# A change to a kernel

A Trainium2 kernel in raw Bass. Each change is traced through the code before it is run; then its result is given, and at the end why.

## The inputs

From the reference program:

~~~python
kernel_name = 'mk_seq_preln_d1_jaxref_r4_3fe075'
~~~

The reference program's inputs, by name, type and shape:

~~~text
L0_attn_inputs: float32 [16, 512, 256]
L0_attn_W_qkv: float32 [256, 4096]
L0_attn_W_out: float32 [2048, 256]
L0_ffn_U1: float32 [256, 64]
L0_ffn_V1: float32 [64, 1024]
L0_ffn_b1: float32 [1024]
L0_ffn_U2: float32 [1024, 64]
L0_ffn_V2: float32 [64, 256]
L0_ffn_b2: float32 [256]
~~~

## The kernel

This version passes the check below. Parts that the changes do not touch are left out, as marked.

~~~python
from contextlib import ExitStack
import concourse.bass as bass
from concourse import mybir
F32 = mybir.dt.float32
F16 = mybir.dt.float16
BF16 = mybir.dt.bfloat16
ALU = mybir.AluOpType
ACT = mybir.ActivationFunctionType
P = 128
D = 256
DC = D // P
S = 512
T = S // P
HD = 64
KV = 16
QD = 2 * KV * HD
KD = KV * HD
FF = 1024
FC = FF // P
RANK = 64
RING = 8
SEG = 5
AUG = 10
AUG0, MAX0 = 64, 96
ATT = 7
EPS = 1e-5
W_SCALE, WO_SCALE, FFN_SCALE = 16.0, 32.0, 8.0
Q_OUT = 1.0 / (W_SCALE * 8.0)
KV_OUT = 1.0 / W_SCALE
# ... lines 30 to 32 left out
P_AT = {(h, kt): (n, off) for n, blocks in enumerate(SCORE_BLOCKS) for h, kt, off, _ in blocks}
MAX_BLOCKS = [[(0, 3, 0)], [(0, 2, 0), (0, 0, 384)], [(0, 1, 0), (1, 1, 256)],
              [(1, 3, 0)], [(1, 2, 0), (1, 0, 384)]]
K_DMAS, Q_DMAS = 6, 4
# ... lines 37 to 42 stand in the diff
LN1_AT = {(9 + t, 3): t for t in range(T)}
RSTD2_AT = {(9 + t, 0): t for t in range(T)}
LN2_AT = {(9 + t, 2): t for t in range(T)}
LN2_T_AT = {(9 + t, 3): t for t in range(T)}
# ... lines 47 to 93 left out
PROJ = {use: k % BANKS for k, use in enumerate(projection_order())}
MULTIPLES = (1, 2, 4, 8, 16, 32, 64, 80, 128, 192)
FREE = 1
FIRST, MID, LAST, TAIL = "first", "mid", "last", "tail"
# ... lines 98 to 116 left out
def out_before(i, s):
    kv = s - ATT - 1
    return 16 * i + (kv - OUT_RING) // OUT_GROUP * OUT_GROUP + OUT_GROUP
def out_in(mode, s):
    return mode in (FIRST, MID) if s >= OUT_LAG else mode in (MID, LAST)
def in_stage(mode, s, lag):
    return s >= lag if mode == FIRST else s < lag if mode == LAST else mode == MID
def layer(nc, x, w_qkv, w_out, u1, v1, b1, u2, v2, b2, k_aug, q_aug, ident_d, ident_b_d, causal_d, out):
    B = x.shape[0]
    ctx = ExitStack()
    with ctx:
# ... lines 128 to 131 left out
        def sem(name):
            return ctx.enter_context(nc.semaphore(name))
        wqkv = [sb(f"wqkv_{p}", [P, DC, QD + 2 * KD], F16) for p in ("hi", "lo")]
        wo = [sb(f"wo_{p}", [P, KV, D], F16) for p in ("hi", "lo")]
        u1s = [sb(f"u1_{p}", [P, DC, RANK], F16) for p in ("hi", "lo")]
        v1s = [sb(f"v1_{p}", [P, FF], F16) for p in ("hi", "lo")]
        v2s = [sb(f"v2_{p}", [P, D], F16) for p in ("hi", "lo")]
        u2s = sb("u2_hi_lo", [P, FC, 2 * RANK], F16)
        b1c = sb("b1_cols", [P, FC], F32)
        b2b = sb("b2_rows", [P, D], F32)
        ident = sb("ident", [P, P], F32)
        ident_b = sb("ident_bf16", [P, P], BF16)
        causal = sb("causal", [P, S], BF16)
        nhalf = sb("nhalf", [P, T], F32)
        qab = sb("q_operands", [P, 2, RING, 2, S], F16)
        qa, qb = qab[:, 0, :, :, :], qab[:, 1, :, :, :]
        qs = [sb(f"q_pair_{p}", [P, 2, S], F16) for p in ("hi", "lo")]
        ks = [sb(f"k_pair_{p}", [P, S], F16) for p in ("hi", "lo")]
        ka = sb("k_lo_hi", [P, RING, S], F16)
        kb = sb("k_hi_aug", [P, RING, S], F16)
        v_hi = sb("v_hi_one", [P, T, KV, HD + 1], F16)
        v_lo = sb("v_lo", [P, T, KV, HD], F16)
        p_f = sb("p_f32", [P, 3, 512], F32)
        p_hi = sb("p_hi", [P, 2, SEG, 512], F16)
        p_lo = sb("p_lo", [P, 2, SEG, 512], F16)
        o_f = sb("o_f32", [P, 2, T, 2 * HD], F32)
        o_hl = sb("o_hi_lo", [P, 2, 2, S], F16)
        rden = sb("rden", [P, 2, T], F32)
        ot = sb("o_t", [P, OUT_RING, 2, S], F16)
        ot_half = [ot[:, half * OUT_RING // 2:(half + 1) * OUT_RING // 2, :, :] for half in range(2)]
        staged_wo = [o.rearrange("p r a b -> p (r a b)").bitcast(F32).rearrange("p (c n) -> p c n", n=D) for o in ot_half]
        mcol = sb("row_max", [P, 2, 8, T], F32)
        mt = [sb(f"neg_max_t_{p}", [8 * T, P], F16) for p in ("hi", "lo")]
        xt = sb("x_rows", [P, T, D], F32)
        xnt = [sb(f"xn_t_{p}", [P, DC, S], F16) for p in ("hi", "lo")]
# ... lines 167 to 171 left out
        xacc = sb("x_acc", [P, T, D], F32)
        x2 = sb("x2_rows", [P, T, D], F32)
# ... lines 174 to 177 left out
        x2nt = [sb(f"x2n_t_{p}", [P, DC, P], F16) for p in ("hi", "lo")]
        pp = sb("ffn_p_hi_lo", [P, S], F16)
        h_f = sb("h_f32", [P, 2, S], F32)
        q_sum = sb("ffn_q_sum", [P, S], F32)
        x2n = h_f[:, 0, 0:D]
        h_hi = sb("h_hi", [P, 2, S], F16)
        h_lo = sb("h_lo", [P, 2, S], F16)
        qf_hi, qf_lo = h_hi[:, 0, :], h_lo[:, 0, :]
        score_bank = [psum("scores0"), psum("scores1")]
# ... lines 187 to 195 stand in the diff
        kaug_in = [sem(f"kaug_in{r}") for r in range(RING // 2)]
        m_in = [sem("m_in0"), sem("m_in1")]
        ot_in = [sem("ot_in0"), sem("ot_in1")]
        pe_scores, pe_max, pe_av, pe_m = sem("pe_scores"), sem("pe_max"), sem("pe_av"), sem("pe_m")
        pe_ln1, pe_ln2, pe_q, pe_k, pe_v = sem("pe_ln1"), sem("pe_ln2"), sem("pe_q"), sem("pe_k"), sem("pe_v")
        pe_op, pe_pp, pe_h, pe_u2, pe_y = sem("pe_op"), sem("pe_pp"), sem("pe_h"), sem("pe_u2"), sem("pe_y")
        hi_q, hi_k, hi_v, hi_o, hi_m = sem("hi_q"), sem("hi_k"), sem("hi_v"), sem("hi_o"), sem("hi_m")
        hi_ln1, hi_ln2, hi_pp, hi_qf = sem("hi_ln1"), sem("hi_ln2"), sem("hi_pp"), sem("hi_qf")
        exp_done, hi_p, lo_p = sem("exp_done"), sem("hi_p"), sem("lo_p")
        gelu_done, hi_h, lo_h = sem("gelu_done"), sem("hi_h"), sem("lo_h")
        u_acc = sem("ffn_q_sum_done")
        max_done, lo_q, lo_k, lo_v, lo_o, lo_m = sem("max_done"), sem("lo_q"), sem("lo_k"), sem("lo_v"), sem("lo_o"), sem("lo_m")
        lo_ln1, lo_ln2, lo_pp, lo_qf = sem("lo_ln1"), sem("lo_ln2"), sem("lo_pp"), sem("lo_qf")
        recip_done, o_done, y_done, b2_done = sem("recip_done"), sem("o_done"), sem("y_done"), sem("b2_done")
        st1, ag1, ve1, rs1, xn_done = sem("ln1_stats"), sem("ln1_aggr"), sem("ln1_veps"), sem("ln1_rstd"), sem("ln1_done")
        nm1 = sem("ln1_neg_mean_rstd")
# ... lines 212 to 217 stand in the diff
            if not count.regs:
                return count.value()
            if not count.plus:
                return count.regs[count.times]
            count.regs["eng"].reg_add(count.regs["target"], count.regs[count.times], count.plus)
            return count.regs["target"]
        def max_place(s, n):
            return max_bank[(SEG * s + n) % 2], 2
        def iterations(name, eng, body):
            body(Count(0), FIRST)
# ... lines 228 to 234 left out
            return 0 <= ffn_batch(i, s).value() < B
        def x_src(b):
            return x[b].rearrange("(t p) d -> p t d", p=P)
# ... lines 238 to 271 stand in the diff
                            if SEG * (i * KV + s - 7) > 0:
                                sp.wait_ge(pe_scores, at(SEG * (i * KV + s - 7)))
                            sp.dma_start(kb[AUG0:AUG0 + AUG, r0:r0 + 2, :],
                                         k_aug[:, s - 1:s + 1, :]).then_inc(kaug_in[r0 // 2], 16)
                            sp.wait_ge(hi_k, at(i * (KV // 2) + (s + 1) // 2))
                            for j in range(2):
                                mine = ks[0][j * HD:(j + 1) * HD, :]
                                sp.dma_start(kb[0:HD, r0 + j, :], mine).then_inc(kdup_in[r0 // 2], 16)
                                sp.dma_start(ka[HD:P, r0 + j, :], mine).then_inc(kdup_in[r0 // 2], 16)
                            sp.wait_ge(lo_k, at(i * (KV // 2) + (s + 1) // 2))
                            for j in range(2):
                                sp.dma_start(ka[0:HD, r0 + j, :], ks[1][j * HD:(j + 1) * HD, :]).then_inc(kdup_in[r0 // 2], 16)
                    if in_stage(mode, s, ATT + 2):
                        slot, kv = (s - 1) % 2, (s - ATT - 2) % KV
                        sp.wait_ge(lo_o, at(g - ATT - 1))
                        sp.sem_inc(gate, 1)
                        sp.dma_start_transpose(ot[:, kv % OUT_RING, :, :].rearrange("p a (t q) -> p (a t) q", q=P),
                                               o_hl[:, slot, :, :].rearrange("p a q -> p (a q)")).then_inc(ot_in[slot], 16)
                    if s % 4 == 2 and in_stage(mode, s, 6):
                        gr = i * 4 + (s - 6) // 4
                        sp.wait_ge(lo_m, at(gr + 1))
                        r0 = (s - 6) % RING
                        for part in range(2):
                            sp.dma_start(qb[MAX0 + part:MAX0 + part + 1, r0:r0 + 4, :, :].rearrange("o a b (t q) -> o (a b t) q", q=P),
# ... lines 296 to 301 stand in the diff
                        sp.wait_ge(hi_q, at(g + 1))
                        for h in range(2):
                            mine = qs[0][h * HD:(h + 1) * HD, s % 2, :]
                            sp.dma_start(qab[0:HD, :, r, h, :], mine.unsqueeze(1).to_broadcast([HD, 2, S])).then_inc(qdup_in[r], 16)
                        sp.wait_ge(lo_q, at(g + 1))
                        for h in range(2):
                            sp.dma_start(qa[HD:P, r, h, :], qs[1][h * HD:(h + 1) * HD, s % 2, :]).then_inc(qdup_in[r], 16)
                    if s in range(OUT_LAG - 2, OUT_LAG + 2) and mode in (FIRST, MID):
                        t = s - (OUT_LAG - 2)
# ... lines 311 to 313 left out
                    if s == X_LOAD and mode in (FIRST, MID):
                        sp.wait_ge(pe_ln1, at(2 * (i + 1)))
                        sp.dma_start(xt[:, :, :], x_src((i + 1).value() % B)).then_inc(x_in, 16)
# ... lines 317 to 322 left out
            sp.wait_ge(x_in, 16 * (B + 1))
        @block.tensor
        def _(pe):
# ... lines 326 to 331 left out
            def split_mm(out_ap, lhs, rhs, first=True, last=True):
                mm(out_ap, lhs[1], rhs[0], first, False)
                mm(out_ap, lhs[0], rhs[1], False, False)
                return mm(out_ap, lhs[0], rhs[0], False, last)
            pe.wait_ge(ident_in, 16)
            def transpose_x(b, pair):
                bank = proj_bank[PROJ["x", pair]]
                if pair == 0:
                    pe.wait_ge(xn_done, at(T * (b + 1)))
                for c in range(DC):
                    for t in range(2):
                        col = (c * 2 + t) * P
                        last = nc.tensor.transpose(bank[:, col:col + P], xt[:, 2 * pair + t, c * P:(c + 1) * P], ident[:, :])
                last.then_inc(pe_ln1, 1)
# ... lines 346 to 352 stand in the diff
                    if b in proj_free:
                        read, times = proj_free[b]
                        pe.wait_ge(read, at(times))
                    proj_free[b] = (semaphore, count)
                    return proj_bank[b]
                def scores(s, n):
                    a = i * KV + s - ATT
                    r = (s - ATT) % RING
# ... lines 361 to 367 left out
                    for h, kt, off, width in SCORE_BLOCKS[n]:
                        keys = slice(kt * P, (kt + 1) * P)
                        o = bank[:, off:off + width]
                        mm(o, ka[:, r, keys], qa[:, r, h, kt * P:S], True, False)
                        mm(o[:, 0:P], causal[:, S - P:S], ident_b[:, :], False, False)
                        last = mm(o, kb[:, r, keys], qb[:, r, h, kt * P:S], False, True)
                    last.then_inc(pe_scores, 1)
                def max_scores(s, n):
                    g = i * KV + s - 2
                    r = (s - 2) % RING
# ... lines 378 to 383 stand in the diff
                    bank, back = max_place(s, n)
                    if SEG * g + n + 1 - back > 0:
                        pe.wait_ge(max_done, at(SEG * g + n + 1 - back))
                    for h, qt, off in MAX_BLOCKS[n]:
                        width = (qt + 1) * P
                        last = mm(bank[:, off:off + width], qb[0:MAX0, r, h, qt * P:(qt + 1) * P],
                                  kb[0:MAX0, r, 0:width], True, True)
                    last.then_inc(pe_max, 1)
# ... lines 392 to 397 left out
                def attend(s, h):
                    a = i * KV + s - ATT - 1
                    kv, slot = (s - ATT - 1) % KV, (s - 1) % 2
                    if h == 0:
                        pe.wait_ge(lo_p, at(SEG * (a + 1)))
                        if kv % 8 == 0:
                            pe.wait_ge(lo_v, at(i * 8 + (4 if kv == 0 else 0)))
# ... lines 405 to 407 left out
                    for qt in range(T):
                        for kt in range(qt + 1):
                            n, off = P_AT[h, kt]
                            cols = slice(off + (qt - kt) * P, off + (qt - kt + 1) * P)
                            o = o_bank[:, qt * (HD + 1):(qt + 1) * (HD + 1)]
                            mm(o, p_lo[:, slot, n, cols], v_hi[:, kt, kv, :], kt == 0, False)
# ... lines 414 to 420 stand in the diff
                    last.then_inc(semaphore, 1)
                def project_v(s):
# ... lines 423 to 428 stand in the diff
                    last.then_inc(pe_v, 1)
                def project_out(s):
                    group, t = out_use(s)
                    bank = next_proj(("out", s), acc_done, 16 * i + s - OUT_LAG + 1)
                    if t == 0:
                        for slot in range(2):
                            pe.wait_ge(ot_in[slot], at(16 * (8 * i + (s - OUT_LAG) // 2 + 2)))
                    for k in range(OUT_GROUP):
                        kv = OUT_GROUP * group + k
                        last = split_mm(bank[:, 0:D], [ot[:, kv % OUT_RING, part, t * P:(t + 1) * P] for part in range(2)],
                                        [w[:, kv, :] for w in wo], k == 0, k == OUT_GROUP - 1)
                    last.then_inc(pe_op, 1)
                def transpose_x2(t):
# ... lines 442 to 444 left out
                    for c in range(DC):
                        last = nc.tensor.transpose(bank[:, c * P:(c + 1) * P], x2n[:, c * P:(c + 1) * P], ident[:, :])
                    last.then_inc(pe_ln2, 1)
                def ffn_p(t):
# ... lines 449 to 451 left out
                    for c in range(DC):
                        last = split_mm(bank[0:RANK, 0:P], [w[:, c, :] for w in u1s],
                                        [v[:, c, :] for v in x2nt], c == 0, c == DC - 1)
                    last.then_inc(pe_pp, 1)
                def ffn_h(f, pair):
                    for c in (2 * pair, 2 * pair + 1):
# ... lines 458 to 460 left out
                        mm(bank[:, :], v1s[1][:, c * P:(c + 1) * P], pp[:, :], True, False)
                        mm(bank[:, :], v1s[0][:, c * P:(c + 1) * P], pp[:, :], False, True).then_inc(pe_h, 1)
                def ffn_u2(f, pair):
                    bank = next_proj(("u", pair), u_acc, f * 4 + pair + 1)
                    for c in (2 * pair, 2 * pair + 1):
                        pe.wait_ge(hi_h, at(f * FC + c + 1))
                        mm(bank[:, :], u2s[:, c, :], h_hi[:, c % 2, :], c % 2 == 0, False)
                        pe.wait_ge(lo_h, at(f * FC + c + 1 + FREE))
                        mm(bank[:, :], u2s[:, c, :], h_lo[:, c % 2, :], False, c % 2 == 1).then_inc(pe_u2, 1)
                def ffn_y(f, pair):
# ... lines 471 to 473 left out
                    for t in range(2):
                        tok = slice((2 * pair + t) * P, (2 * pair + t + 1) * P)
                        last = split_mm(bank[:, t * D:(t + 1) * D], [qf_hi[:, tok], qf_lo[:, tok]],
                                        [v[:, :] for v in v2s])
                    last.then_inc(pe_y, 1)
# ... lines 479 to 489 stand in the diff
                        if (s, n) in H_PAIRS and ffn_in(i, s):
                            ffn_h(ffn_batch(i, s), H_PAIRS[s, n])
                        if n == MAX_SEG and s % 4 == 2 and in_stage(mode, s, 6):
# ... lines 493 to 495 left out
                        if (s, n) in X_PAIRS and mode in (FIRST, MID):
# ... lines 497 to 499 left out
                        if n == K_SEG and s % 2 == 1 and mode in (FIRST, MID):
# ... lines 501 to 504 left out
                        if n == q_segment(s) and mode in (FIRST, MID):
# ... lines 506 to 510 left out
                        if (s, n) in LN2_T_AT and mode != FIRST:
                            transpose_x2(LN2_T_AT[s, n])
                        if n == V_SEG and s % 8 < 4 and mode in (FIRST, MID):
                            project_v(s)
                        if (s, n) in U1_AT and mode != FIRST:
# ... lines 516 to 519 left out
                        if (s, n) in U2_PAIRS and ffn_in(i, s):
                            ffn_u2(ffn_batch(i, s), U2_PAIRS[s, n])
            iterations("pe", pe, body)
        @block.scalar
# ... lines 524 to 551 stand in the diff
                def exponentiate(s, n):
                    count = SEG * (i * KV + s - ATT) + n
                    act.wait_ge(pe_scores, at(count + 1))
                    back = 2 if s == 0 and n < 2 else 3
# ... lines 556 to 559 left out
                def high_p(s, n):
# ... lines 561 to 566 left out
                    copy(p_hi[:, s % 2, n, :], p_f[:, k % 3, :]).then_inc(hi_p, 1)
                def high_k(s):
                    act.wait_ge(pe_k, at(i * (KV // 2) + (s + 1) // 2))
                    landed = K_DMAS * 16 * (2 * i + (s - 3) // RING + 1)
                    if landed > 0:
                        act.wait_ge(kdup_in[(s - 3) % RING // 2], at(landed))
                    copy(ks[0][:, :], proj("k", s)[:, :], KV_OUT).then_inc(hi_k, 1)
                def high_q(s):
                    g = i * KV + s
                    act.wait_ge(pe_q, at(g + 1))
                    landed = Q_DMAS * 16 * (2 * i + (s - 2) // RING + 1)
                    if landed > 0:
                        act.wait_ge(qdup_in[(s - 2) % RING], at(landed))
                    copy(qs[0][:, s % 2, :], proj("q", s)[:, :], Q_OUT).then_inc(hi_q, 1)
                for s in steps(mode):
# ... lines 582 to 588 stand in the diff
                            high_p(s, n - 1)
                        if n == 0 and in_stage(mode, s, ATT + 1):
                            if s > 0:
                                high_p(s - 1, SEG - 1)
                            else:
                                a = i * KV - ATT - 1
                                act.wait_ge(exp_done, at(SEG * (a + 1)))
                                copy(p_hi[:, 1, SEG - 1, :], p_f[:, (SEG * KV - 1) % 3, :]).then_inc(hi_p, 1)
                        if in_stage(mode, s, ATT):
                            exponentiate(s, n)
                        if n == MAX_SEG and s % 4 == 2 and in_stage(mode, s, 6):
# ... lines 600 to 604 left out
                            copy(mt[0][:, :], proj("max", s)[0:8 * T, 0:P], -1.0).then_inc(hi_m, 1)
                        if n == O_SEG and in_stage(mode, s, ATT + 1):
                            a, slot = g - ATT - 1, s % 2
                            landed = 16 * (8 * i + (s - ATT - 1) // 2)
                            if landed > 0:
                                act.wait_ge(ot_in[slot], at(landed))
# ... lines 611 to 614 left out
                            copy(o_hl[:, slot, 0, :], o_f[:, slot, :, :].rearrange("p t c -> p (t c)")).then_inc(hi_o, 1)
                        if (s, n) in X_PAIRS and mode in (FIRST, MID):
# ... lines 617 to 619 left out
                        if n == K_SEG and s % 2 == 1 and mode in (FIRST, MID):
                            high_k(s)
                        if (s, n) in LN1_AT and mode in (FIRST, MID):
# ... lines 623 to 625 left out
                            nc.scalar.activation(xt[:, t, :], xt[:, t, :], ACT.Identity, bias=nmr[:, t:t + 1],
                                                 scale=rstd[:, t:t + 1]).then_inc(xn_done, 1)
                        if mode != FIRST:
                            if (s, n) in LN2_T_AT:
# ... lines 630 to 632 left out
                                copy(x2nt[0][:, :, :], proj("ln2", LN2_T_AT[s, n])[:, 0:D].rearrange("p (c q) -> p c q", c=DC)).then_inc(hi_ln2, 1)
                        if ffn_in(i, s):
                            f = ffn_batch(i, s)
                            if (s, n) in H_PAIRS:
                                for c in (2 * H_PAIRS[s, n], 2 * H_PAIRS[s, n] + 1):
                                    act.wait_ge(pe_h, at(f * FC + c + 1 + FREE))
                                    act.wait_ge(lo_h, at(f * FC + max(c - 1, 0) + FREE))
                                    nc.scalar.activation(h_f[:, c % 2, :], proj("h", c)[:, :], ACT.Gelu_apprx_tanh,
                                                         bias=b1c[:, c:c + 1], scale=1.0 / FFN_SCALE).then_inc(gelu_done, 1)
                            if (s, n) == QF_AT:
                                act.wait_ge(u_acc, at((f + 1) * 4))
                                copy(qf_hi, q_sum[:, :], 1.0 / FFN_SCALE).then_inc(hi_qf, 1)
                        if n == V_SEG and s % 8 < 4 and mode in (FIRST, MID):
                            t, half = s % 8, s // 8
                            act.wait_ge(pe_v, at(i * 8 + half * 4 + t + 1))
                            if 2 * (i * KV + (0 if half else -8)) > 0:
                                act.wait_ge(pe_av, at(2 * (i * KV + (0 if half else -8))))
                            copy(v_hi[:, t, half * 8:(half + 1) * 8, 0:HD],
                                 proj("v", s)[:, :].rearrange("p (k d) -> p k d", d=HD), KV_OUT).then_inc(hi_v, 1)
                        if (s, n) in U1_AT and mode != FIRST:
# ... lines 653 to 656 left out
                            copy(pp[0:RANK, t * P:(t + 1) * P], proj("p", t)[0:RANK, 0:P], 1.0 / FFN_SCALE).then_inc(hi_pp, 1)
            iterations("act", act, body)
        @block.vector
        def _(dve):
            def low(out_ap, bank, high, scale):
                return nc.vector.scalar_tensor_tensor(out=out_ap, in0=bank, scalar=scale, in1=high,
                                                      op0=ALU.mult, op1=ALU.subtract)
            def ln1_first():
                dve.wait_ge(x_in, 16)
                for t in range(T):
                    nc.vector.bn_stats(bst[:, t, :], xt[:, t, :]).then_inc(st1, 1)
                dve.wait_ge(st1, T)
                dve.sem_inc(gate, 1)
                for t in range(T):
# ... lines 671 to 706 stand in the diff
                low(xnt[1][:, :, cols], proj_bank[PROJ["x", pair]][:, :].rearrange("p (c q) -> p c q", c=DC),
# ... lines 708 to 714 stand in the diff
                def maxima(s, n):
                    g = i * KV + s - 2
                    if n == 0 and (s - 2) % 4 == 0:
                        if i * 4 + (s - 2) // 4 - 1 > 0:
# ... lines 719 to 721 left out
                    for h, qt, off in MAX_BLOCKS[n]:
                        bank = max_place(s, n)[0][:, off:off + (qt + 1) * P]
                        col = 2 * ((s - 2) % 4) + h
                        last = nc.vector.tensor_tensor_reduce(
                            out=bank, in0=bank, in1=causal[:, (T - 1 - qt) * P:S], scale=1.0, scalar=-3e38,
                            op0=ALU.add, op1=ALU.max, accum_out=mcol[:, (s - 2) // 4 % 2, col, qt:qt + 1])
                    last.then_inc(max_done, 1)
                def add_out(to, s, of):
                    t = out_use(s)[1]
                    nc.vector.scalar_tensor_tensor(out=to[:, t, :], in0=proj("out", s)[:, 0:D], scalar=1.0 / WO_SCALE,
                                                   in1=of[:, t, :], op0=ALU.mult, op1=ALU.add).then_inc(acc_done, 1)
                def normalise(s, h):
                    a = i * KV + s - ATT - 1
                    dve.wait_ge(pe_av, at(2 * a + h + 1))
                    o = o_bank[:, 0:T * (HD + 1)].rearrange("p (t c) -> p t c", t=T)
                    nc.vector.reciprocal(rden[:, h, :], o[:, :, HD]).then_inc(recip_done, 1)
                    if h == 0:
                        if a > 1:
                            dve.wait_ge(lo_o, at(a - 1))
                    dve.wait_ge(recip_done, at(2 * a + h + 1))
                    nc.vector.tensor_tensor(o_f[:, (s - ATT - 1) % 2, :, h * HD:(h + 1) * HD], o[:, :, 0:HD],
                                            rden[:, h, :].unsqueeze(2).to_broadcast([P, T, HD]),
# ... lines 744 to 749 stand in the diff
                            u = (i - 1) * 4 + t
                            dve.wait_ge(rs2, at(u + 1))
                            if t == 0:
                                dve.wait_ge(lo_h, at((i - 1) * FC + FREE))
                            dve.wait_ge(pe_ln2, at(u + FREE))
                            nc.vector.tensor_scalar(x2n[:, :], x2[:, t, :], agg2[:, t, 0:1], rstd2[:, t:t + 1],
                                                    ALU.subtract, ALU.mult).then_inc(x2n_done, 1)
                        if n == MAX_SEG and s % 4 == 2 and in_stage(mode, s, 6):
                            dve.wait_ge(hi_m, at(i * 4 + (s - 6) // 4 + 1))
                            low(mt[1][:, :], proj("max", s)[0:8 * T, 0:P], mt[0][:, :], -1.0).then_inc(lo_m, 1)
# ... lines 760 to 762 left out
                        if segment == V_SEG and sv % 8 < 4 and mode in (FIRST, MID):
                            t, half = sv % 8, sv // 8
                            heads = slice(half * 8, (half + 1) * 8)
                            dve.wait_ge(hi_v, at(i * 8 + half * 4 + t + 1))
                            low(v_lo[:, t, heads, :], proj("v", sv)[:, :].rearrange("p (k d) -> p k d", d=HD),
                                v_hi[:, t, heads, 0:HD], KV_OUT).then_inc(lo_v, 1)
                        if n == K_SEG + k_lag(s) and s % 2 == 1 and mode in (FIRST, MID):
                            dve.wait_ge(hi_k, at(i * (KV // 2) + (s + 1) // 2))
                            low(ks[1][:, :], proj("k", s)[:, :], ks[0][:, :], KV_OUT).then_inc(lo_k, 1)
                        if n == q_segment(s) + q_lag(s) and mode in (FIRST, MID):
                            dve.wait_ge(hi_q, at(g + 1))
                            low(qs[1][:, s % 2, :], proj("q", s)[:, :], qs[0][:, s % 2, :], Q_OUT).then_inc(lo_q, 1)
                        if (s, n) in X_PAIRS and mode in (FIRST, MID):
                            low_x(i + 1, X_PAIRS[s, n])
                        if n == OUT_SEG and out_in(mode, s):
                            group, t = out_use(s)
                            dve.wait_ge(pe_op, at(16 * i + s - OUT_LAG + 1))
# ... lines 780 to 782 left out
                            elif group < KV // OUT_GROUP - 1:
# ... lines 784 to 788 left out
                        if mode != FIRST:
                            if n == OUT_SEG and s in range(OUT_LAG - T, OUT_LAG):
                                t = out_use(s)[1]
                                u = (i - 1) * 4 + t
                                dve.wait_ge(acc_done, at(16 * i + s - OUT_LAG + 1))
# ... lines 794 to 804 left out
                        if ffn_in(i, s):
                            f = ffn_batch(i, s)
                            if (s, n) in SPLIT_PAIRS:
                                pair = SPLIT_PAIRS[s, n]
                                for c in (2 * pair, 2 * pair + 1):
# ... lines 810 to 812 left out
                                    elif c == 0:
                                        dve.wait_ge(pe_y, at(2 * f + FREE))
                                    nc.vector.tensor_copy(h_hi[:, c % 2, :], h_f[:, c % 2, :]).then_inc(hi_h, 1)
                            if (s, n) == QF_AT:
                                dve.wait_ge(hi_qf, at(f + 1))
                                low(qf_lo, q_sum[:, :], qf_hi, 1.0 / FFN_SCALE).then_inc(lo_qf, 1)
                            if (s, n) == Y_AT:
                                for pair in range(2):
# ... lines 821 to 823 left out
                                    rows = x2[:, 2 * pair:2 * pair + 2, :]
                                    nc.vector.scalar_tensor_tensor(out=rows, in0=proj("y", pair)[:, :].rearrange("p (t d) -> p t d", d=D),
                                                                   scalar=1.0 / FFN_SCALE, in1=rows, op0=ALU.mult,
# ... lines 827 to 839 left out
                        if mode in (FIRST, MID):
                            if (s, n) in ST1_AT:
                                t = ST1_AT[s, n]
                                if t == 0:
                                    dve.wait_ge(x_in, at(16 * (i + 2)))
# ... lines 845 to 853 left out
                            if (s, n) == NMR1_AT:
                                dve.wait_ge(rs1, at(i + 2))
                                nc.vector.scalar_tensor_tensor(out=nmr[:, :], in0=agg[:, :, 0], scalar=-1.0, in1=rstd[:, :],
                                                               op0=ALU.mult, op1=ALU.mult).then_inc(nm1, 1)
                        if (s, n) in U1_AT and mode != FIRST:
                            t = U1_AT[s, n]
# ... lines 860 to 884 stand in the diff
                    nc.gpsimd.tensor_tensor(p_lo[:, slot, n, :], p_f[:, k % 3, :], p_hi[:, slot, n, :],
                                            ALU.subtract).then_inc(lo_p, 1)
                for s in steps(mode):
                    for n in range(SEG):
# ... lines 889 to 892 left out
                        if n == 0 and in_stage(mode, s, ATT + 2):
                            slot = (s - ATT - 2) % 2
                            pool.wait_ge(hi_o, at(i * KV + s - ATT - 1))
                            nc.gpsimd.tensor_tensor(o_hl[:, slot, 1, :], o_f[:, slot, :, :].rearrange("p t c -> p (t c)"),
                                                    o_hl[:, slot, 0, :], ALU.subtract).then_inc(lo_o, 1)
                        if (s, n) == RS1_AT and mode in (FIRST, MID):
                            power1(i + 1)
                        if mode != FIRST:
                            if (s, n) in RSTD2_AT:
                                t = RSTD2_AT[s, n]
                                pool.wait_ge(ve2, at((i - 1) * 4 + t + 1))
                                nc.gpsimd.tensor_tensor(rstd2[:, t:t + 1], veps2[:, t:t + 1], nhalf[:, 0:1],
                                                        ALU.pow).then_inc(rs2, 1)
                            if before(s, n, 1) in LN2_AT:
                                t = LN2_AT[before(s, n, 1)]
                                pool.wait_ge(x2n_done, at((i - 1) * 4 + t + 1))
                                nc.gpsimd.tensor_tensor(x2[:, t, :], x2[:, t, :], b2b[:, :], ALU.add).then_inc(b2_done, 1)
                        if (s, n) in SPLIT_PAIRS and ffn_in(i, s):
                            f, pair = ffn_batch(i, s), SPLIT_PAIRS[s, n]
                            for c in (2 * pair, 2 * pair + 1):
                                    pool.wait_ge(hi_h, at(f * FC + c + 1))
                                    nc.gpsimd.tensor_tensor(h_lo[:, c % 2, :], h_f[:, c % 2, :], h_hi[:, c % 2, :],
                                                            ALU.subtract).then_inc(lo_h, 1)
            pool.wait_ge(const_in, 64)
# ... lines 917 to 919 left out
def constants():
# ... lines 921 to 925 left out
    pos = np.arange(S, dtype=np.float64)
    sk = (s1 + s2)[:, None] * pos[None, :]
    parts = []
    for _ in range(3):
        part = sk.astype(np.float16).astype(np.float64)
        parts.append(part)
        sk = sk - part
    k_aug = np.zeros((AUG, KV, S), np.float16)
    q_aug = np.zeros((AUG, RING, 2, S), np.float16)
    for h in range(2):
        rows = [parts[0][h::2], np.broadcast_to(-s1[h::2, None], (KV, S)), parts[1][h::2],
# ... lines 937 to 941 left out
    causal = np.zeros((P, S), np.float32)
    causal[:, S - P:] = np.where(np.arange(P)[None, :] > np.arange(P)[:, None], np.float32(-1e30), np.float32(0))
    return k_aug, q_aug.reshape(AUG, RING * 2 * S), ident, causal
def kernel(**inputs):
# ... lines 946 to 952 left out
    k_aug, q_aug, ident, causal = constants()
# ... lines 954 to 964 left out
~~~

## The check

Each version is built for the chip and then run in the instruction-level simulator with its race detector on. The run must end, and the outputs must be finite and agree with the reference within bounds. A version can fail by a data race, a semaphore race, a deadlock, NaN or inf, wrong values, a read of memory that it has not written, or a refusal by the build. The simulator fills memory that was never written with NaN and refuses most reads of bytes that still belong to an earlier tile.

## Change 1, to the kernel above

~~~diff
--- before.py
+++ after.py
@@ -37,6 +37,11 @@
 MAX_SEG, K_SEG, V_SEG, O_SEG = 2, 0, 4, 4
 OUT_RING, OUT_GROUP, OUT_LAG, OUT_SEG = 8, 4, 12, 4
 X_LOAD = 1
+W_COLS = 512
+W_ORDER = (0, 6, 4, 1, 2, 3, 5, 7)
+DVE_PARTS = 4
+W_AT = {(0, 0): 4, (1, 3): 5, (2, 3): 6, (3, 3): 7}
+SMALL_AT, WO_AT = (4, 3), {(5, 3): 0, (6, 3): 1}
 ST1_AT = {(4 + t, 2): t for t in range(T)}
 AG1_AT = {(4 + t, 3): t for t in range(T)}
 VE1_AT, RS1_AT, NMR1_AT = (7, 4), (8, 2), (8, 4)
@@ -187,9 +192,13 @@
         max_bank = [psum("max_scores0"), psum("max_scores1")]
         o_bank = psum("o_acc")
         proj_bank = [psum(f"proj{b}") for b in range(BANKS)]
-        w_in = [sem(f"w_in{n}") for n in range(4)]
-        ident_in, const_in, split_hi, split_done, set_done = sem("ident_in"), sem("const_in"), sem("split_hi"), sem("split_done"), sem("set_done")
-        zeroed, qaug_in, x_in, k_rows = sem("zeroed"), sem("qaug_in"), sem("x_in"), sem("k_rows_set")
+        w_in = [sem(f"w_in{n}") for n in range(len(W_ORDER))]
+        wo_in, small_in = [sem("wo_in0"), sem("wo_in1")], sem("small_in")
+        ident_in, const_in, nhalf_set, set_done = sem("ident_in"), sem("const_in"), sem("nhalf_set"), sem("set_done")
+        w_hi, wo_hi, small_hi = sem("w_hi"), sem("wo_hi"), sem("small_hi")
+        w_lo, w_lo_pool, wo_lo = sem("w_lo"), sem("w_lo_pool"), sem("wo_lo")
+        qaug_in = [sem(f"qaug_in{r}") for r in range(RING)]
+        zeroed, x_in, k_rows = sem("zeroed"), sem("x_in"), sem("k_rows_set")
         xres_in, y_out = [sem(f"xres_in{t}") for t in range(T)], sem("y_out")
         qdup_in = [sem(f"qdup_in{r}") for r in range(RING)]
         kdup_in = [sem(f"kdup_in{r}") for r in range(RING // 2)]
@@ -212,6 +221,13 @@
         acc_done, st2, ag2, ve2, rs2, x2n_done = sem("acc_done"), sem("ln2_stats"), sem("ln2_aggr"), sem("ln2_veps"), sem("ln2_rstd"), sem("ln2_done")
         gate = sem("gate")
         block = ctx.enter_context(nc.Block())
+        def staged_w(c, part):
+            slot = qab[:, c, W_ORDER[part], :, :]
+            return slot.rearrange("p a b -> p (a b)").bitcast(F32)
+        def w_cols(part):
+            return slice(W_ORDER[part] * W_COLS, (W_ORDER[part] + 1) * W_COLS)
+        def w_low_done(part):
+            return (w_lo, part + 1) if part < DVE_PARTS else (w_lo_pool, part - DVE_PARTS + 1)
         def at(count):
             if not isinstance(count, Count):
                 return count
@@ -238,34 +254,38 @@
         @block.sync
         def _(sp):
             sp.sem_inc(y_out, FREE)
-            stage = [qa, qb]
             sp.dma_start(xt[:, :, :], x_src(0)).then_inc(x_in, 16)
             sp.dma_start(ident[:, :], ident_d).then_inc(ident_in, 16)
-            for c in range(DC):
-                sp.dma_start(stage[c][:, :, :, :].rearrange("p a b c -> p (a b c)").bitcast(F32),
-                             w_qkv[c * P:(c + 1) * P, :]).then_inc(w_in[c], 16)
-            for half in range(2):
-                sp.dma_start(staged_wo[half],
-                             w_out[half * KV // 2 * P:(half + 1) * KV // 2 * P, :].rearrange("(c p) n -> p c n", p=P)).then_inc(w_in[2], 16)
+            for part in range(len(W_ORDER)):
+                for c in range(DC):
+                    sp.dma_start(staged_w(c, part), w_qkv[c * P:(c + 1) * P, w_cols(part)]).then_inc(w_in[part], 16)
+                if part == DVE_PARTS - 1:
+                    sp.dma_start(causal[:, :], causal_d).then_inc(const_in, 16)
+                    sp.dma_start(ident_b[:, :], ident_b_d).then_inc(const_in, 16)
+                    sp.dma_start(b1c[:, :], b1).then_inc(const_in, 16)
+                    sp.dma_start(b2b[:, :], b2.rearrange("(o d) -> o d", o=1).to_broadcast([P, D])).then_inc(const_in, 16)
             small = p_hi[:, :, :, :].rearrange("p a b c -> p (a b c)").bitcast(F32)
             for r in range(2):
                 rows = slice(r * RANK, (r + 1) * RANK)
-                sp.dma_start(small[rows, 0:FF], v1).then_inc(w_in[3], 16)
-                sp.dma_start(small[rows, 1536:1536 + D], v2).then_inc(w_in[3], 16)
+                sp.dma_start(small[rows, 0:FF], v1).then_inc(small_in, 16)
+                sp.dma_start(small[rows, 1536:1536 + D], v2).then_inc(small_in, 16)
             sp.dma_start(small[:, 1024:1536].rearrange("p (c r) -> p c r", r=RANK),
-                         u2.rearrange("(c p) r -> p c r", p=P)).then_inc(w_in[3], 16)
+                         u2.rearrange("(c p) r -> p c r", p=P)).then_inc(small_in, 16)
             sp.dma_start(small[:, 1792:1792 + DC * RANK].rearrange("p (c r) -> p c r", r=RANK),
-                         u1.rearrange("(c p) r -> p c r", p=P)).then_inc(w_in[3], 16)
-            sp.dma_start(causal[:, :], causal_d).then_inc(const_in, 16)
-            sp.dma_start(ident_b[:, :], ident_b_d).then_inc(const_in, 16)
-            sp.dma_start(b1c[:, :], b1).then_inc(const_in, 16)
-            sp.dma_start(b2b[:, :], b2.rearrange("(o d) -> o d", o=1).to_broadcast([P, D])).then_inc(const_in, 16)
-            sp.wait_ge(zeroed, 1)
-            sp.wait_ge(k_rows, 2)
-            sp.dma_start(qb[AUG0:AUG0 + AUG, :, :, :].rearrange("p a b c -> p (a b c)"), q_aug).then_inc(qaug_in, 16)
+                         u1.rearrange("(c p) r -> p c r", p=P)).then_inc(small_in, 16)
+            for half in range(2):
+                sp.dma_start(staged_wo[half],
+                             w_out[half * KV // 2 * P:(half + 1) * KV // 2 * P, :].rearrange("(c p) n -> p c n", p=P)).then_inc(wo_in[half], 16)
+            def first_use(r):
+                sp.wait_ge(*w_low_done(W_ORDER.index(r)))
+                sp.wait_ge(zeroed, W_ORDER.index(r) + 1)
+                sp.dma_start(qb[AUG0:AUG0 + AUG, r, :, :].rearrange("p b c -> p (b c)"),
+                             q_aug[:, r * 2 * S:(r + 1) * 2 * S]).then_inc(qaug_in[r], 16)
             def body(i, mode):
                 for s in steps(mode):
                     g = i * KV + s
+                    if mode == FIRST and s == 1:
+                        sp.wait_ge(k_rows, 2)
                     if mode in (FIRST, MID):
                         if s % 2 == 1:
                             r0 = (s - 1) % RING
@@ -296,6 +316,8 @@
                                          mt[part][:, :]).then_inc(m_in[(s - 6) // 4 % 2], 16)
                     if mode in (FIRST, MID):
                         r = s % RING
+                        if mode == FIRST and s < RING:
+                            first_use(r)
                         if s % 2 == 0 and SEG * (i * KV + s - 7) > 0:
                             sp.wait_ge(pe_scores, at(SEG * (i * KV + s - 7)))
                             sp.sem_inc(gate, 1)
@@ -346,7 +368,6 @@
             transpose_x(0, 0)
             transpose_x(0, 1)
             proj_free = {PROJ["x", pair]: (lo_ln1, pair + 1) for pair in range(2)}
-            pe.wait_ge(split_done, 3)
             def body(i, mode):
                 def next_proj(use, semaphore, count):
                     b = PROJ[use]
@@ -378,6 +399,8 @@
                     if n == 0:
                         use = 2 * i + (s - 2) // RING + 1
                         pe.wait_ge(qdup_in[r], at(Q_DMAS * 16 * use))
+                        if mode == FIRST and s - 2 < RING:
+                            pe.wait_ge(qaug_in[r], 16)
                         if s % 2 == 0:
                             pe.wait_ge(kdup_in[r // 2], at(K_DMAS * 16 * use))
                             pe.wait_ge(kaug_in[r // 2], at(16 * use))
@@ -414,7 +437,11 @@
                             mm(o[:, 0:HD], p_hi[:, slot, n, cols], v_lo[:, kt, kv, :], False, False)
                             last = mm(o, p_hi[:, slot, n, cols], v_hi[:, kt, kv, :], False, kt == qt)
                     last.then_inc(pe_av, 1)
+                def weights(part):
+                    if mode == FIRST:
+                        pe.wait_ge(*w_low_done(W_ORDER.index(part)))
                 def project(bank, col, semaphore):
+                    weights(col // W_COLS)
                     for c in range(DC):
                         last = split_mm(bank[:, :], [w[:, c, col:col + P] for w in wqkv],
                                         [v[:, c, :] for v in xnt], c == 0, c == DC - 1)
@@ -423,6 +450,7 @@
                     t, half = s % 8, s // 8
                     bank = next_proj(("v", s), lo_v, i * 8 + half * 4 + t + 1)
                     col = QD + KD + half * 512
+                    weights(col // W_COLS)
                     for c in range(DC):
                         last = split_mm(bank[:, :], [v[:, c, t * P:(t + 1) * P] for v in xnt],
                                         [w[:, c, col:col + 512] for w in wqkv], c == 0, c == DC - 1)
@@ -479,11 +507,12 @@
                 for s in steps(mode):
                     if mode == FIRST and s == 2:
                         pe.wait_ge(k_rows, 2)
-                        pe.wait_ge(qaug_in, 16)
                     if mode == FIRST and s == 6:
                         pe.wait_ge(const_in, 64)
                     if mode == FIRST and s == 8:
                         pe.wait_ge(set_done, 1)
+                    if mode == FIRST and s == OUT_LAG:
+                        pe.wait_ge(wo_lo, 2)
                     for n in range(SEG):
                         if in_stage(mode, s, ATT):
                             scores(s, n)
@@ -524,28 +553,33 @@
         def _(act):
             def copy(out_ap, in_ap, scale=1.0):
                 return nc.scalar.activation(out_ap, in_ap, ACT.Copy, scale=scale)
-            for c, stage in enumerate((qa, qb)):
-                act.wait_ge(w_in[c], 16)
-                src = stage[:, :, :, :].rearrange("p a b c -> p (a b c)").bitcast(F32)
-                copy(wqkv[0][:, c, :], src, W_SCALE).then_inc(split_hi, 1)
+            def high_w(part):
+                act.wait_ge(w_in[part], 16 * DC)
+                for c in range(DC):
+                    last = copy(wqkv[0][:, c, w_cols(part)], staged_w(c, part), W_SCALE)
+                    if part >= DVE_PARTS:
+                        last = copy(staged_w(c, part), staged_w(c, part), W_SCALE)
+                last.then_inc(w_hi, 1)
+            for part in range(DVE_PARTS):
+                high_w(part)
             def high_x(b, pair):
                 act.wait_ge(pe_ln1, at(2 * b + pair + 1))
                 copy(xnt[0][:, :, pair * 256:(pair + 1) * 256],
                      proj_bank[PROJ["x", pair]][:, :].rearrange("p (c q) -> p c q", c=DC)).then_inc(hi_ln1, 1)
             high_x(0, 0)
             high_x(0, 1)
-            act.wait_ge(w_in[2], 32)
-            for half in range(2):
-                last = copy(wo[0][:, half * KV // 2:(half + 1) * KV // 2, :], staged_wo[half], WO_SCALE)
-            last.then_inc(split_hi, 1)
-            act.wait_ge(w_in[3], 96)
-            small = p_hi[:, :, :, :].rearrange("p a b c -> p (a b c)").bitcast(F32)
-            copy(v1s[0][:, :], small[:, 0:FF], FFN_SCALE)
-            copy(u2s[:, :, 0:RANK], small[:, 1024:1536].rearrange("p (c r) -> p c r", r=RANK), FFN_SCALE)
-            copy(v2s[0][:, :], small[:, 1536:1536 + D], FFN_SCALE)
-            copy(u1s[0][:, :, :], small[:, 1792:1792 + DC * RANK].rearrange("p (c r) -> p c r", r=RANK),
-                 FFN_SCALE).then_inc(split_hi, 1)
-            act.wait_ge(const_in, 64)
+            def high_wo(half):
+                act.wait_ge(wo_in[half], 16)
+                copy(wo[0][:, half * KV // 2:(half + 1) * KV // 2, :], staged_wo[half], WO_SCALE)
+                copy(staged_wo[half], staged_wo[half], WO_SCALE).then_inc(wo_hi, 1)
+            def high_small():
+                act.wait_ge(small_in, 96)
+                small = p_hi[:, :, :, :].rearrange("p a b c -> p (a b c)").bitcast(F32)
+                copy(v1s[0][:, :], small[:, 0:FF], FFN_SCALE)
+                copy(u2s[:, :, 0:RANK], small[:, 1024:1536].rearrange("p (c r) -> p c r", r=RANK), FFN_SCALE)
+                copy(v2s[0][:, :], small[:, 1536:1536 + D], FFN_SCALE)
+                copy(u1s[0][:, :, :], small[:, 1792:1792 + DC * RANK].rearrange("p (c r) -> p c r", r=RANK),
+                     FFN_SCALE).then_inc(small_hi, 1)
             def body(i, mode):
                 def proj(*use):
                     return proj_bank[PROJ[use]]
@@ -582,7 +616,15 @@
                     g = i * KV + s
                     if mode == FIRST and s == ATT:
                         act.wait_ge(set_done, 1)
+                        act.wait_ge(const_in, 64)
                     for n in range(SEG):
+                        if mode == FIRST:
+                            if (s, n) in W_AT:
+                                high_w(W_AT[s, n])
+                            if (s, n) == SMALL_AT:
+                                high_small()
+                            if (s, n) in WO_AT:
+                                high_wo(WO_AT[s, n])
                         if n == q_segment(s) + 1 and mode in (FIRST, MID):
                             high_q(s)
                         if n > 0 and in_stage(mode, s, ATT):
@@ -671,36 +713,31 @@
                     nc.vector.bn_aggr(agg[:, t, :], bst[:, t, :]).then_inc(ag1, 1)
                 dve.wait_ge(ag1, T)
                 nc.vector.tensor_scalar(veps[:, :], agg[:, :, 1], EPS, None, ALU.add).then_inc(ve1, 1)
+                low_w(0)
                 dve.wait_ge(rs1, 1)
                 for t in range(T):
                     nc.vector.tensor_scalar(xt[:, t, :], xt[:, t, :], agg[:, t, 0:1], rstd[:, t:t + 1],
                                             ALU.subtract, ALU.mult).then_inc(xn_done, 1)
+            def low_w(part):
+                dve.wait_ge(w_hi, part + 1)
+                for c in range(DC):
+                    last = low(wqkv[1][:, c, w_cols(part)], staged_w(c, part), wqkv[0][:, c, w_cols(part)], W_SCALE)
+                last.then_inc(w_lo, 1)
             dve.sem_inc(y_done, FREE)
             dve.sem_inc(lo_qf, FREE)
-            nc.vector.memset(nhalf[:, :], -0.5).then_inc(split_done, 1)
+            nc.vector.memset(nhalf[:, :], -0.5).then_inc(nhalf_set, 1)
             ln1_first()
-            for c, stage in enumerate((qa, qb)):
-                dve.wait_ge(split_hi, at(c + 1))
-                src = stage[:, :, :, :].rearrange("p a b c -> p (a b c)").bitcast(F32)
-                low(wqkv[1][:, c, :], src, wqkv[0][:, c, :], W_SCALE).then_inc(split_done, 1)
+            low_w(1)
             small = p_hi[:, :, :, :].rearrange("p a b c -> p (a b c)").bitcast(F32)
-            def split_rest(s):
-                if s < 4:
-                    if s == 0:
-                        dve.wait_ge(split_hi, 3)
-                    kv = slice(s * KV // 4, (s + 1) * KV // 4)
-                    there = slice(s % 2 * KV // 4, (s % 2 + 1) * KV // 4)
-                    low(wo[1][:, kv, :], staged_wo[s // 2][:, there, :], wo[0][:, kv, :], WO_SCALE)
-                elif s == 4:
-                    dve.wait_ge(split_hi, 4)
-                    low(v1s[1][:, :], small[:, 0:FF], v1s[0][:, :], FFN_SCALE)
-                elif s == 5:
-                    low(u2s[:, :, RANK:2 * RANK], small[:, 1024:1536].rearrange("p (c r) -> p c r", r=RANK),
-                        u2s[:, :, 0:RANK], FFN_SCALE)
-                    low(v2s[1][:, :], small[:, 1536:1536 + D], v2s[0][:, :], FFN_SCALE)
-                    low(u1s[1][:, :, :], small[:, 1792:1792 + DC * RANK].rearrange("p (c r) -> p c r", r=RANK),
-                        u1s[0][:, :, :], FFN_SCALE)
-                    nc.vector.memset(v_hi[:, :, :, HD:HD + 1], 1.0).then_inc(set_done, 1)
+            def split_small():
+                dve.wait_ge(small_hi, 1)
+                low(v1s[1][:, :], small[:, 0:FF], v1s[0][:, :], FFN_SCALE)
+                low(u2s[:, :, RANK:2 * RANK], small[:, 1024:1536].rearrange("p (c r) -> p c r", r=RANK),
+                    u2s[:, :, 0:RANK], FFN_SCALE)
+                low(v2s[1][:, :], small[:, 1536:1536 + D], v2s[0][:, :], FFN_SCALE)
+                low(u1s[1][:, :, :], small[:, 1792:1792 + DC * RANK].rearrange("p (c r) -> p c r", r=RANK),
+                    u1s[0][:, :, :], FFN_SCALE)
+                nc.vector.memset(v_hi[:, :, :, HD:HD + 1], 1.0).then_inc(set_done, 1)
             def low_x(b, pair):
                 dve.wait_ge(hi_ln1, at(2 * b + pair + 1))
                 cols = slice(pair * 256, (pair + 1) * 256)
@@ -708,7 +745,8 @@
                     xnt[0][:, :, cols], 1.0).then_inc(lo_ln1, 1)
             low_x(0, 0)
             low_x(0, 1)
-            dve.wait_ge(const_in, 64)
+            for part in range(2, DVE_PARTS):
+                low_w(part)
             def body(i, mode):
                 def proj(*use):
                     return proj_bank[PROJ[use]]
@@ -744,6 +782,8 @@
                                             ALU.mult).then_inc(o_done, 1)
                 for s in steps(mode):
                     g = i * KV + s
+                    if mode == FIRST and s == 2:
+                        dve.wait_ge(const_in, 64)
                     for n in range(SEG):
                         if (s, n) in LN2_AT and mode != FIRST:
                             t = LN2_AT[s, n]
@@ -860,25 +900,39 @@
                             dve.wait_ge(hi_pp, at((i - 1) * 4 + t + 1))
                             cols = slice(t * P, (t + 1) * P)
                             low(pp[RANK:P, cols], proj("p", t)[0:RANK, 0:P], pp[0:RANK, cols], 1.0 / FFN_SCALE).then_inc(lo_pp, 1)
-                    if mode == FIRST:
-                        split_rest(s)
+                    if mode == FIRST and s == SMALL_AT[0] + 1:
+                        split_small()
             iterations("dve", dve, body)
         @block.gpsimd
         def _(pool):
             pool.sem_inc(lo_h, FREE)
-            pool.wait_ge(split_done, 1)
+            pool.wait_ge(nhalf_set, 1)
             def power1(b):
                 pool.wait_ge(ve1, at(b + 1))
                 nc.gpsimd.tensor_tensor(rstd[:, :], veps[:, :], nhalf[:, :], ALU.pow).then_inc(rs1, 1)
             power1(0)
-            pool.wait_ge(rs1, 1)
+            pool.wait_ge(xn_done, T)
             nc.gpsimd.memset(kb[HD:P, :, :].bitcast(F32), 0.0).then_inc(k_rows, 1)
             pool.wait_ge(k_rows, 1)
             nc.gpsimd.memset(kb[MAX0:MAX0 + 2, :, :], 1.0).then_inc(k_rows, 1)
             pool.wait_ge(k_rows, 2)
-            pool.wait_ge(split_done, 3)
-            nc.gpsimd.memset(qb[HD:P, :, :, :].bitcast(F32), 0.0).then_inc(zeroed, 1)
-            pool.wait_ge(zeroed, 1)
+            for part, r in enumerate(W_ORDER):
+                if part > 0:
+                    pool.wait_ge(zeroed, part)
+                if part >= DVE_PARTS:
+                    pool.wait_ge(w_hi, part + 1)
+                    for c in range(DC):
+                        last = nc.gpsimd.tensor_tensor(wqkv[1][:, c, w_cols(part)], staged_w(c, part),
+                                                       wqkv[0][:, c, w_cols(part)], ALU.subtract)
+                    last.then_inc(w_lo_pool, 1)
+                pool.wait_ge(*w_low_done(part))
+                nc.gpsimd.memset(qb[HD:P, r, :, :].bitcast(F32), 0.0).then_inc(zeroed, 1)
+            pool.wait_ge(zeroed, len(W_ORDER))
+            for half in range(2):
+                pool.wait_ge(wo_hi, half + 1)
+                rows = slice(half * KV // 2, (half + 1) * KV // 2)
+                nc.gpsimd.tensor_tensor(wo[1][:, rows, :], staged_wo[half], wo[0][:, rows, :],
+                                        ALU.subtract).then_inc(wo_lo, 1)
             def body(i, mode):
                 def low_p(count, slot, n, k):
                     pool.wait_ge(hi_p, at(count + 1))
~~~

### Trace

1. Hunks in order.
 - Constants: `W_COLS`, `W_ORDER`, `DVE_PARTS`, `W_AT`, `SMALL_AT`, `WO_AT`.
 - Semaphores: `w_in` grows to 8. `wo_in`, `small_in`, `w_hi`, `wo_hi`, `small_hi`, `w_lo`, `w_lo_pool`, `wo_lo`, `nhalf_set` and `qaug_in[8]` are new.
 - Helpers: `staged_w`, `w_cols`, `w_low_done`.
 - SP: w_qkv is staged in 8 column parts, constants are issued after part 3, and w_out goes last. `first_use(r)` is added and the `k_rows` wait moves to s=1.
 - PE: `split_done` is removed. `qaug_in[r]`, `weights(part)` and `wo_lo` waits are added.
 - ACT: `high_w`, `high_wo` and `high_small` are added, partly in the loop. The const wait moves to s=7.
 - DVE: `low_w` and `split_small` are added. The const wait moves to s=2.
 - Pool: it takes the low halves of parts 4..7 and of wo, zeroes per slot, and waits on `xn_done`.

2. Shapes. `qab[:, c, r, :, :]` holds 2*512 F16, which is 512 F32 after the bitcast, equal to `W_COLS`. Eight parts give 4096 = QD + 2*KD = 2048 + 2048. Each half of `ot` is 4*2*512 = 4096 F16 = 2048 F32 = 8 x 256, matching `wo[1][:, rows, :]`. The q_aug slice `r*2*S:(r+1)*2*S` has 1024 columns, equal to `qb[.., r, :, :]`. All agree.

3. Which part does each projection need? Q at step s uses columns in block s//4 (0..3). K at odd s uses blocks 4 and 5. V uses 3072//512 = 6 and 3584//512 = 7. With `W_ORDER = (0, 6, 4, 1, 2, 3, 5, 7)`, block 0 is part 0, 6 is 1, 4 is 2, 1 is 3, 2 is 4, 3 is 5, 5 is 6 and 7 is 7. `weights(col // W_COLS)` passes a block number and `W_ORDER.index(part)` turns it into a part, so the lookup is right. The waits become w_lo >= 1..4 or w_lo_pool >= 1..4. Each follows a wait on `w_hi`, so the high half is covered too. MID has no wait, and needs none after FIRST.

4. Arithmetic. For parts 0..3, DVE computes staged*16 - hi. For parts 4..7, ACT first writes hi = f16(16w), then rescales staging in place, and Pool subtracts hi from the scaled value. Could DVE see rescaled data and multiply twice? The rescale sits behind `if part >= DVE_PARTS`, and DVE runs only parts 0..3. For wo only Pool makes the low half, from scaled data. Powers of two keep the F32 values exact, so the numbers match the old ones.

5. ACT in place: the first copy reads staging and the second writes it, with no wait between. This is a write after a read on one engine. The Trainium skill's tensor engine page calls ACT strict FIFO, and the second copy reads only what DMA wrote, so no value depends on an uncompleted ACT write. The `w_hi` increment rides on the last copy, behind the earlier ones in that FIFO.

6. Semaphore totals. `w_in[part]`: 2 DMAs, 32, waited at `16 * DC` = 32. `small_in`: 4 + 2 = 6 DMAs, 96, waited at 96. `const_in`: 64. `wo_in[half]`: 16. `qaug_in[r]`: one DMA, 16. Every DMA wait is for the full sum, so no partial completion can meet it. Roughly 115 semaphores stay below the 256 on the core, of which some are reserved.

7. `pool.wait_ge(xn_done, T)`: DVE adds 4 for batch 0, and ACT adds for batch 1 from (9,3). Could ACT's increments meet Pool's wait? The batch 1 `rstd` comes from `power1(1)`, which Pool issues in its body, after this wait. DVE's `nmr` waits for `rs1` at 2 before ACT's rows use it. The two sets are ordered.

8. Slot reuse. `first_use(r)` waits for the low halves of that slot's part and `zeroed >= index+1`, then sends q_aug; the q copies follow on SP. r=0: w_lo 1, zeroed 1. r=1: w_lo 4, zeroed 4. r=2: w_lo_pool 1, zeroed 5. r=5: w_lo_pool 3, zeroed 7. r=7: w_lo_pool 4, zeroed 8. Pool's memset of `qb[HD:P, r]` waits on `w_low_done(part)`, and both c values finish before that increment. The max row write at s=6 touches slots 0..3 and at s=10 slots 4..7, all past `first_use`. PE waits for `qaug_in[r]` at s = r+2, through s=9, and scores of that slot come later at s = r+7. Closed.

9. Deadlock between ACT, Pool and SP? SP at s=2 needs ACT (0,0). At s=3 it needs (1,3), at s=5 (2,3), at s=7 (3,3). ACT's `high_q(s)` needs `qdup_in[s-2]`: `high_q(2)` needs SP s=0, `high_q(3)` needs SP s=1, which needs only zeroed 4. `high_k(3)` needs SP s=1. So ACT through (3,3) never needs a slot whose part is still to come. `high_q(4)` needs SP s=2, hence w_hi 5, given at (0,0). `high_q(7)` needs slot 5, hence w_hi 7. No cycle.

10. Pool stays in its prologue until `wo_hi` 2, at ACT (6,3). Does anything before that need Pool's body? `lo_p` and `exponentiate` begin at s=7, `lo_o` at s=9, `power1(1)` at (8,2), and lo_m, lo_q, lo_k and lo_v are DVE's. ACT at (6,2) needs the PE max transpose, fed by DVE. DVE's `split_small` at the end of s=5 waits on ACT (4,3). None loops back.

11. Prologue chain: ACT `high_w(0..3)` waits on DMAs only; DVE `low_w(0)` waits w_hi 1, then normalises x; PE transposes; ACT `high_x`; DVE `low_w(1)`, `low_x`, then parts 2 and 3. PE's q at s=0 needs part 0 only. `low_w` is defined before `ln1_first()` is called. It progresses.

12. Removed waits. The old `split_done` 3 preceded `low_x`, so it never guarded `xnt` for PE; that wait lies in left-out lines. Causal's first DVE reader is `maxima` at s=2, behind the new const wait. PE's `ident_b` and `causal` are first read at s=7, behind s=6. `b1c` is read by ACT after s=7. `kb` rows: SP waits `k_rows` 2 at s=1, before the first k_aug DMA.

13. Other staging. `small` lives in `p_hi`; ACT first writes `p_hi` at s=7, after `set_done`, which follows `split_small`. `staged_wo` lives in `ot`; SP's transposes start at s=9 after `lo_o`, which Pool issues after both wo subtractions, and each core works in order. PE waits `wo_lo` 2 at s=12, the first `project_out`.

14. Operand legality: Pool reads SBUF only, F32 minus F16 into F16, the same form as its `p_lo` subtraction. No new PSUM access appears.

15. Weighing: no fault is found. The riskiest access is SP's q copies and Pool's zeroing over still-staged weights; `sp.wait_ge(*w_low_done(W_ORDER.index(r)))` with the `zeroed` wait closes the first, and Pool's `pool.wait_ge(*w_low_done(part))` closes the second. The remaining risk is the left-out lines and ACT's in-place rescale. The forecast is a pass.

Verdict before the run: it passes the check (chance of passing: 84 in 100).

### Result

The version passed the check. It also gave the right result on a Trainium2 chip.

## Why change 1 passed

A near version failed with a data race:

~~~text
RaceCondition: Serialization hazard (Pool instruction with Q7 core 0 writing SBUF partitions 96-111 then Pool instruction with Q7 core 2 writing SBUF partitions 96-111): the earlier instruction is Pool instruction #8 and engine Pool is only synchronized with Pool instructions through #7 when the current instruction issues; two Q7 cores both reading, or both writing, the same 16 SBUF partitions at the same time can corrupt data and hang the Pool engine (seen on trn2 hardware). Make the Pool engine wait for the earlier instruction's completion before it issues the current one.
Earlier instruction:
[cut]
~~~

From that version to this one:

~~~diff
--- before.py
+++ after.py
@@ -916,5 +916,8 @@
             pool.wait_ge(k_rows, 1)
             nc.gpsimd.memset(kb[MAX0:MAX0 + 2, :, :], 1.0).then_inc(k_rows, 1)
+            pool.wait_ge(k_rows, 2)
             for part, r in enumerate(W_ORDER):
+                if part > 0:
+                    pool.wait_ge(zeroed, part)
                 if part >= DVE_PARTS:
                     pool.wait_ge(w_hi, part + 1)
@@ -925,4 +928,5 @@
                 pool.wait_ge(*w_low_done(part))
                 nc.gpsimd.memset(qb[HD:P, r, :, :].bitcast(F32), 0.0).then_inc(zeroed, 1)
+            pool.wait_ge(zeroed, len(W_ORDER))
             for half in range(2):
                 pool.wait_ge(wo_hi, half + 1)
~~~

The version holds because consecutive Pool instructions that write the same partitions through different Q7 cores are separated by completion waits. Cores count from the operand's start partition. `kb[MAX0:MAX0 + 2, :, :]` starts at 96, so core 0 serves 96-111. `qb[HD:P, r, :, :]` starts at 64, so core 2 does. The near version lacked `pool.wait_ge(k_rows, 2)` between them. Its message reports core 0 then core 2 writing 96-111, with Pool synchronized only through #7 while #8 is the earlier instruction. The likely pair is that `kb` memset and the first `qb` memset; the message prints no operands.

The same rule applies to the full-height `tensor_tensor` calls, which start at 0 and give 96-111 to core 6. `pool.wait_ge(zeroed, part)` separates each from the previous memset, `pool.wait_ge(*w_low_done(part))` separates it from the next, and `pool.wait_ge(zeroed, len(W_ORDER))` covers the wo subtractions. Dropping each of those alone was not run. The wait `pool.wait_ge(xn_done, T)`, which replaces `pool.wait_ge(rs1, 1)`, still covers `power1(0)`, because DVE waits `rs1` before it increments `xn_done`.

The deciding rule is in the message. The GPSIMD page supports its basis: consecutive Pool instructions are no barrier between cores. The run on the chip gave the right result.

The trace in hindsight. The forecast was right. It rested on steps 8 to 10 and 13, which order slot reuse and progress, but the place most easily broken was never examined: no step asks which Q7 core serves 96-111 in neighbouring Pool instructions, and step 7 checks `xn_done` only for stray increments.

Step 9 is false where SP s=1 "needs only zeroed 4": it also waits `k_rows` 2, `w_lo` 4, and `hi_k`, `lo_k`, `hi_q` and `lo_q`. No cycle follows.

The pass settles the possible deadlock in step 9; of ACT's in-place rescale in step 5 it shows only that the check reported nothing. Step 12's account of PE's `xnt` wait rested on left-out lines.

To carry over. When a change adds or reorders Pool instructions whose operands start at different partitions (here 0, 64 and 96), work out which core serves each block of 16 and find a completion wait or an explicit drain between two that both read, or both write, a block through different cores, even if the tensors differ.
